# A change to a kernel

A Trainium2 kernel in raw Bass. Each change is traced through the code before it is run; then its result is given, and at the end why.

## The inputs

From the reference program:

~~~python
kernel_name = 'mk_decoder_preln_d1_seqx_r8_b2b85b'
~~~

The reference program's inputs, by name, type and shape:

~~~text
x: float32 [32, 56, 256]
ctx_2048: float32 [32, 1500, 256]
mask_BxS2_ik0: int32 [32, 1500]
L0_attn_W_kvd: float32 [256, 64]
L0_attn_b_kvd: float32 [64]
L0_attn_W_ku: float32 [64, 2048]
L0_attn_b_ku: float32 [2048]
L0_attn_W_vu: float32 [64, 2048]
L0_attn_b_vu: float32 [2048]
L0_attn_W_kr: float32 [64, 1024]
L0_attn_b_kr: float32 [1024]
L0_attn_W_qd: float32 [256, 192]
L0_attn_b_qd: float32 [192]
L0_attn_W_qu: float32 [192, 2048]
L0_attn_b_qu: float32 [2048]
L0_attn_W_qr: float32 [192, 1024]
L0_attn_b_qr: float32 [1024]
L0_attn_W_o: float32 [2048, 256]
L0_attn_b_o: float32 [256]
L0_xattn_Wq: float32 [256, 256]
L0_xattn_bq: float32 [256]
L0_xattn_Wk: float32 [256, 256]
L0_xattn_bk: float32 [256]
L0_xattn_Wv: float32 [256, 256]
L0_xattn_bv: float32 [256]
L0_xattn_Wo: float32 [256, 256]
L0_xattn_bo: float32 [256]
L0_xattn_ln_gamma: float32 [256]
L0_xattn_ln_beta: float32 [256]
L0_xattn_residual_scale: float32 []
L0_ffn_w_gating: float32 [2, 256, 1024]
L0_ffn_w_linear: float32 [1024, 256]
~~~

## The kernel

This version passes the check below. Parts that the changes do not touch are left out, as marked.

~~~python
from contextlib import ExitStack
import numpy as np
import concourse.bass as bass
from concourse import mybir
F32 = mybir.dt.float32
F32R = mybir.dt.float32r
BF16 = mybir.dt.bfloat16
FP8 = mybir.dt.float8e4
I32 = mybir.dt.int32
ACT = mybir.ActivationFunctionType
ALU = mybir.AluOpType
AX_X = mybir.AxisListType.X
P = 128
B, S, H = 32, 56, 256
KT = H // P
PAIRS = B // 2
T = 2 * S
SUP = 4
PPS = PAIRS // SUP
N = PPS * T
# ... lines 21 to 33 left out
CHUNKS = 3
CK = CL // CHUNKS
TPC = CK // TK
XD = H // NH
HPT = P // XD
QW = HPT * S
PR = 4
CLIP = 50.0
E_HI, E_LO = float(np.exp(np.float64(CLIP))), float(np.exp(np.float64(-CLIP)))
RS_MAX = 0.3
# ... lines 44 to 49 stand in the diff
        banks = ctx.enter_context(nc.psum_tensor("banks", [P, 8, 512], F32))
        bank = [banks[:, i, :] for i in range(8)]
        X = ctx.enter_context(nc.sbuf_tensor("X", [T, PAIRS, H], F32))
        ident = ctx.enter_context(nc.sbuf_tensor("ident", [P, P], F32))
        latent_attention(nc, d, (bank, X, None, ident, banks))
        MV3 = ctx.enter_context(nc.sbuf_tensor("MV3", [T, PAIRS, 2], F32))
        WG8 = ctx.enter_context(nc.sbuf_tensor("WG8", [P, 2 * KT * F], BF16))
        WL8 = ctx.enter_context(nc.sbuf_tensor("WL8", [P, FT * H], BF16))
        mem = (bank, X, (MV3, WG8, WL8), ident, banks)
        cross_attention(nc, d, mem)
        feed_forward(nc, d, mem, out)
def tools(nc, stack, tag):
    def sb(name, shape, dt=F32):
        return stack.enter_context(nc.sbuf_tensor(f"{tag}_{name}", shape, dt))
    def sem(name):
        return stack.enter_context(nc.semaphore(f"{tag}_{name}"))
# ... lines 66 to 73 left out
def norm_vector(nc, dve, n, rows):
# ... lines 75 to 80 left out
    nc.vector.tensor_scalar(n["var"][:, :], n["mv"][:, :, 1], EPS, None, ALU.add).then_inc(n["var_ready"], 1)
# ... lines 82 to 87 left out
def normalize(nc, n, out, rows, g):
    return nc.vector.tensor_scalar(out, rows[:, g, :], n["mv"][:, g, 0:1], n["rstd"][:, g:g + 1],
                                   ALU.subtract, ALU.mult)
def transpose_rows(nc, pe, XN, ident, bank, xn_ready, bank_read, turned):
    n = 0
    for s in range(SUP):
        pe.wait_ge(xn_ready, PPS * (s + 1))
        for kt in range(KT):
            if n >= 4:
                pe.wait_ge(bank_read, n - 3)
            for p in range(PPS):
                mm = nc.tensor.transpose(bank[n % 4][:, p * T:(p + 1) * T],
                                         XN[:, s * PPS + p, kt * P:(kt + 1) * P], ident[0:T, 0:T])
            mm.then_inc(turned, 1)
            n += 1
def transpose_copies(nc, act, XT, bank, bank_read, turned):
    for n in range(SUP * KT):
        s, kt = n // KT, n % KT
        act.wait_ge(turned, n + 1)
        nc.scalar.activation(XT[:, kt, s * N:(s + 1) * N], bank[n % 4][:, 0:N], ACT.Copy).then_inc(bank_read, 1)
def latent_attention(nc, d, mem):
    bank, X, ffm, ident, banks = mem
    with ExitStack() as stack:
        sb, sem = tools(nc, stack, "la")
# ... lines 112 to 132 left out
def fold_weights(nc, d, mem, la):
    bank, X, ffm, ident, banks = mem
    XT, WD, bD, Aq, AqS, U, BQ, CC, WKR, WKS, BKR, BQS, BKS, WVO, OB, COS, SIN, MASK = la
    ATTN_LOADS = 16
    with ExitStack() as stack:
        sb, sem = tools(nc, stack, "fw")
# ... lines 139 to 142 left out
        WO = sb("WO", [P, NH, H])
        BQU = sb("BQU", [P, NH])
        BVU = sb("BVU", [P, NH])
        BO = sb("BO", [T, H])
# ... lines 147 to 156 left out
        zeroed, ones_ready, prod_ready, bvb_ready = sem("zeroed"), sem("ones_ready"), sem("prod_ready"), sem("bvb_ready")
# ... lines 158 to 171 left out
        with nc.Block() as block:
            @block.sync
            def _(sp):
                sp.dma_start(X[:, :, :], d["x"].rearrange("(g t) h -> t g h", t=T)).then_inc(x_in, 16)
# ... lines 176 to 202 left out
            @block.gpsimd
            def _(pool):
                nc.gpsimd.memset(AW[1][:, :, :], 0.0).then_inc(zeroed, 1)
                nc.gpsimd.memset(U[1][:, :], 0.0).then_inc(zeroed, 1)
                nc.gpsimd.memset(KRW[:, :], 0.0).then_inc(zeroed, 1)
                nc.gpsimd.memset(ONES[:, :], 1.0).then_inc(ones_ready, 1)
                pool.wait_ge(qk_in, 16 * 3)
                nc.gpsimd.tensor_tensor(PROD[:, :], BQU[:, :], KUA[:, :, KVC], ALU.mult).then_inc(prod_ready, 1)
                pool.wait_ge(fold_in, 16 * 4)
                nc.gpsimd.tensor_copy(BVB[:, :, :], BVU[:, :].unsqueeze(2).to_broadcast([P, NH, T])).then_inc(bvb_ready, 1)
                pool.wait_ge(low_ready, 3)
                swap_halves(nc.gpsimd.tensor_copy, 1)
            @block.vector
            def _(dve):
                dve.wait_ge(x_in, 16)
                norm_vector(nc, dve, n1, X)
                for g in range(PAIRS):
                    normalize(nc, n1, XN[:, g, :], X, g).then_inc(xn_ready, 1)
                dve.wait_ge(small_done, 1)
                dve.wait_ge(attn_in, 16 * ATTN_LOADS)
                for b in range(2):
                    r, l = slice(b * RD, (b + 1) * RD), slice((1 - b) * RD, (2 - b) * RD)
                    nc.vector.tensor_copy(BQ[r, b::2], BQ2[r, :])
                    mm = nc.vector.tensor_copy(BQ[l, b::2], bank[6][l, 0:NH // 2])
                mm.then_inc(small_read, 1)
                dve.wait_ge(small_done, 2)
                nc.vector.tensor_copy(CC[:, :], bank[6][0:T, 0:NH]).then_inc(small_read, 1)
                for i in range(2):
                    dve.wait_ge(high_ready, i + 1)
                    nc.vector.tensor_tensor(Aq[1][i][:, :, :], AW[i][:, :, :], Aq[0][i][:, :, :], ALU.subtract).then_inc(low_ready, 1)
                dve.wait_ge(high_ready, 3)
                nc.vector.tensor_tensor(WKR[1][:, :], KRW[:, :], WKR[0][:, :], ALU.subtract).then_inc(low_ready, 1)
                dve.wait_ge(small_done, 3)
                nc.vector.tensor_tensor(OB[:, :], bank[7][0:T, 0:H], BO[:, :], ALU.add).then_inc(small_read, 1)
            @block.scalar
            def _(act):
                norm_scalar(nc, act, n1)
                act.wait_ge(zeroed, 3)
                for j in range(QUADS):
                    for i, rows in enumerate((P, QC - P)):
                        act.wait_ge(qa_done, 2 * j + i + 1)
                        a = bank[4 + i][0:rows, 0:4 * (KVC + 1)].rearrange("p (a b n) -> p a b n", a=2, b=2)
                        for b in range(2):
                            nc.scalar.activation(by_two[i][0:rows, 2 * j:2 * j + 2, b, (1 - b) * KVC:(2 - b) * KVC], a[:, :, b, 0:KVC], ACT.Copy)
                        nc.scalar.activation(U[i][0:rows, 4 * j:4 * j + 4].rearrange("p (a b) -> p a b", b=2), a[:, :, :, KVC], ACT.Copy).then_inc(qa_read, 1)
                transpose_copies(nc, act, XT, bank, bank_read, turned)
                act.wait_ge(qa_read, 2 * QUADS)
                act.wait_ge(attn_in, 16 * ATTN_LOADS)
                for i in range(2):
                    nc.scalar.activation(Aq[0][i][:, :, :], AW[i][:, :, :], ACT.Copy).then_inc(high_ready, 1)
                nc.scalar.activation(WKR[0][:, :], KRW[:, :], ACT.Copy).then_inc(high_ready, 1)
                act.wait_ge(high_ready, 3)
                swap_halves(lambda dst, src: nc.scalar.activation(dst, src, ACT.Copy), 0)
                for i in range(NH // 4):
                    act.wait_ge(vo_done, i + 1)
                    nc.scalar.activation(WVO[:, 2 * i:2 * i + 2, :],
                                         bank[i % 4][:, 0:2 * H].rearrange("p (a n) -> p a n", a=2), ACT.Copy).then_inc(vo_read, 1)
            @block.tensor
            def _(pe):
# ... lines 262 to 277 left out
                pe.wait_ge(prod_ready, 1)
# ... lines 279 to 286 left out
                pe.wait_ge(bank_read, SUP * KT)
# ... lines 288 to 294 left out
def latent_loop(nc, mem, la):
    bank, X, ffm, ident, banks = mem
# ... lines 297 to 306 left out
    with ExitStack() as stack:
        sb, sem = tools(nc, stack, "ll")
# ... lines 309 to 345 left out
        def by_seq(table, rows):
            return table[rows, :].unsqueeze(1).to_broadcast([rows.stop - rows.start, NR // S, S])
# ... lines 348 to 351 left out
        with nc.Block() as block:
            @block.tensor
            def _(pe):
# ... lines 355 to 371 left out
                def project_latents(r, par, first):
                    for m in range(2):
                        await_bank(r, C_TILES + m, first)
                        for kt in range(KT):
                            mm = nc.tensor.matmul(bank[m][:, 0:NR], WD[:, kt, m * P:(m + 1) * P],
                                                  XT[:, kt, bass.ds(r * NR, NR)], start=(kt == 0), stop=(kt == KT - 1))
# ... lines 378 to 421 left out
                def output(u, p):
                    pe.wait_ge(z_ready, u + 1)
                    for m in range(NH // 2):
                        mm = nc.tensor.matmul(bank[O_BANK][0:T, 0:H], ZZ[p][:, m, :], WVO[:, m, :],
                                              start=(m == 0), stop=(m == NH // 2 - 1))
                    mm.then_inc(o_done, 1)
# ... lines 428 to 478 left out
            def _(act):
# ... lines 480 to 485 left out
                def turned(u, k):
                    act.wait_ge(t_done, u + 1)
                    nc.scalar.activation(PT[k % 2][:, :, :], heads(bank[T_BANK][0:T, 0:4 * T]), ACT.Copy).then_inc(pt_ready, 1)
# ... lines 489 to 494 left out
                def round_(r, par, project, attend, older):
# ... lines 496 to 503 left out
                    for k in range(UNITS):
                        u = (r - 1) * UNITS + k
                        if project:
                            if k % 2 == 0:
                                act.wait_ge(c_read, r * 4 + 4)
                                b, a = (k // 2) % 2, k // 4
                                nc.scalar.activation(K[par][latent_rows(b), 8 * a + b:8 * a + 8:2, :],
                                                     C[1][P - KVC:P, :].unsqueeze(1).to_broadcast([KVC, 4, NR]), ACT.Copy).then_inc(kabs_ready, 1)
# ... lines 512 to 527 left out
            def _(dve):
# ... lines 529 to 533 left out
                def sines(r, k, kind, dst, bias):
                    at = place(k, kind)
                    dve.wait_ge(tile_done, r * READS + at - 1)
                    nc.vector.scalar_tensor_tensor(out=seqs(dst), in0=seqs(bank[at % 4][:, 0:NR]), scalar=bias[:, k:k + 1],
                                                   in1=by_seq(SIN, slice(0, P)), op0=ALU.add, op1=ALU.mult).then_inc(tile_read, 1)
                def mask(u, k):
                    dve.wait_ge(s_done, u + 1)
                    nc.vector.tensor_tensor(SC[k % 2][:, :, :], heads(bank[S_BANK][0:T, 0:4 * T]),
                                            MASK[:, :].unsqueeze(1).to_broadcast([T, 4, T]), ALU.add).then_inc(s_masked, 1)
# ... lines 543 to 567 left out
                def round_(r, par, project, attend, older):
# ... lines 569 to 573 left out
                    for k in range(UNITS):
# ... lines 575 to 580 left out
                        if project and k == 1:
# ... lines 582 to 584 left out
                            nc.vector.tensor_tensor(CQ[par][:, :, :], bank[CONSTS % 4][0:T, 0:PPR * NH].rearrange("t (p h) -> t p h", p=PPR),
                                                    CC[:, :].unsqueeze(1).to_broadcast([T, PPR, NH]), ALU.add).then_inc(tile_read, 1)
# ... lines 587 to 598 left out
                        if project:
                            if k == 1:
                                dve.wait_ge(tile_read, r * READS + CONSTS - 1)
                                nc.vector.tensor_scalar(CQS[par][:, :, :], CQ[par][:, :, :], A_SCALE, None, ALU.mult).then_inc(cqs_ready, 1)
# ... lines 603 to 622 left out
            def _(pool):
                def probabilities(u, k):
                    pool.wait_ge(rsum_ready, u + 1)
                    nc.gpsimd.tensor_tensor(PN[k % 2][:, :, :], PE_[k % 2][:, :, :], RI[k % 2][:, :].unsqueeze(2).to_broadcast([T, 4, T]),
                                            ALU.mult).then_inc(pn_ready, 1)
                def add_sines(dst, k, src, before):
                    for q in range(2):
# ... lines 630 to 633 left out
                        nc.gpsimd.tensor_tensor(dst[rows, h, :], dst[rows, h, :], src[k % 2][rows, :], ALU.add).then_inc(rope_ready, 1)
# ... lines 635 to 658 left out
def cross_attention(nc, d, mem):
    bank, X, ffm, ident, banks = mem
    with ExitStack() as stack:
        sb, sem = tools(nc, stack, "xa")
        WO = sb("WO", [P, KT, H])
        WK, WV = ([sb(f"{w}{part}", [P, KT, H], F32R) for part in ("high", "low")] for w in ("WK", "WV"))
        bq, bk, bv = (sb(b, [P, KT]) for b in ("bq", "bk", "bv"))
        BO = sb("BO", [T, H])
        RS = sb("RS", [T, 1])
        GAM, BET = sb("GAM", [T, H]), sb("BET", [T, H])
        QT = [sb(f"QT{part}", [P, KT, B * S], F32R) for part in ("high", "low")]
        D8 = sb("D8", [P, HPT])
        D4 = sb("D4", [P, 4])
        SCL = sb("SCL", [TK, B * TILES])
        BIA = sb("BIA", [TK, B * TILES])
# ... lines 674 to 680 left out
def cross_queries(nc, d, mem, xa, bq, CTX, CH0):
    bank, X, ffm, ident, banks = mem
    WK, WV, WO, bk, bv, BO, RS, GAM, BET, QT, D8, D4, SCL, BIA = xa
    with ExitStack() as stack:
        sb, sem = tools(nc, stack, "xq")
# ... lines 686 to 693 left out
        _MV3, WG8, WL8 = ffm
# ... lines 695 to 704 left out
        with nc.Block() as block:
            @block.sync
            def _(sp):
                for tile, name in ((WQ, "Wq"), (WK0, "Wk"), (WV0, "Wv"), (WO, "Wo")):
                    sp.dma_start(tile[:, :, :], d[name].rearrange("(k p) n -> p k n", p=P)).then_inc(w_in, 16)
                for tile, name in ((bq, "bq"), (bk, "bk"), (bv, "bv"), (BO0, "bo"), (RS0, "rs"), (D8, "diag8"), (D4, "diag4"),
                                   (GAM, "gamma"), (BET, "beta")):
                    sp.dma_start(tile[:, :], d[name]).then_inc(w_in, 16)
                sp.dma_start(MI[:, :], d["mask"]).then_inc(mask_in, 16)
                sp.dma_start(WR[:, :].rearrange("p (a n) -> p a n", a=2 * KT), d["w_gating"].rearrange("g (k p) n -> p (g k) n", p=P)).then_inc(ff_in, 16)
                sp.dma_start(WL[:, :].rearrange("p (m n) -> p m n", m=FT), d["w_linear"].rearrange("(m p) n -> p m n", p=P)).then_inc(ff_in, 16)
                sp.dma_start(CTX[:, :, :], d["ctxT"][0, :, :].rearrange("(k p) n -> p k n", p=P)).then_inc(ctx_in, 16)
                sp.wait_ge(w_in, 16 * 13)
            @block.vector
            def _(dve):
                def clamp_chunk(c):
# ... lines 721 to 723 left out
                    nc.vector.tensor_scalar(CF[c][:, :], HF[c][:, :], FP8_MAX / 2, -FP8_MAX / 2, ALU.min, ALU.max).then_inc(wq_clamped, 1)
                def finish_chunk(c):
                    _src, dst, at = chunks[c]
                    dve.wait_ge(wq_rest, c + 1)
                    nc.vector.scalar_tensor_tensor(out=dst[:, at], in0=DF[c][:, :], scalar=2.0, in1=TF[c][:, :],
                                                   op0=ALU.mult, op1=ALU.add).then_inc(wq_ready, 1)
                norm_vector(nc, dve, n2, X)
                for g in range(PAIRS):
                    normalize(nc, n2, XN[:, g, :], X, g).then_inc(xn_ready, 1)
# ... lines 733 to 735 left out
                nc.vector.tensor_scalar(BO[:, :], BO0[:, :], RS[:, 0:1], None, ALU.mult).then_inc(rs_step, 1)
                for n in range(SUP * KT):
# ... lines 738 to 740 left out
                    nc.vector.scalar_tensor_tensor(out=QT[1][:, m, at], in0=bank[4 + n % 4][:, 0:N], scalar=bq[:, m:m + 1],
                                                   in1=QT[0][:, m, at], op0=ALU.add, op1=ALU.subtract).then_inc(q_read, 1)
# ... lines 743 to 750 left out
            @block.gpsimd
            def _(pool):
                pool.wait_ge(mask_in, 16)
                nc.gpsimd.tensor_copy(MF[:, :], MI[:, :]).then_inc(mask_step, 1)
                pool.wait_ge(mask_step, 1)
                nc.gpsimd.tensor_scalar(AT[:, :], MF[:, :], 0.5, None, ALU.is_gt).then_inc(mask_step, 1)
                pool.wait_ge(mask_step, 2)
                nc.gpsimd.tensor_scalar(SCL[:, :], AT[:, :], 1.0 / float(np.sqrt(XD)), None, ALU.mult).then_inc(mask_step, 1)
                nc.gpsimd.tensor_scalar(BIA[:, :], AT[:, :], CLIP, -CLIP, ALU.mult, ALU.add).then_inc(mask_step, 1)
                for i, (parts, whole) in enumerate(((WK, WK0), (WV, WV0))):
                    pool.wait_ge(high_ready, i + 1)
                    nc.gpsimd.tensor_tensor(parts[1][:, :, :], whole[:, :, :], parts[0][:, :, :], ALU.subtract).then_inc(low_ready, 1)
                for c in range(len(chunks)):
                    pool.wait_ge(wq_clamped, c + 1)
                    nc.gpsimd.tensor_tensor(DF[c][:, :], HF[c][:, :], CF[c][:, :], ALU.subtract).then_inc(wq_rest, 1)
            @block.scalar
            def _(act):
                act.wait_ge(w_in, 16 * 13)
                for parts, whole in ((WK, WK0), (WV, WV0)):
                    nc.scalar.activation(parts[0][:, :, :], whole[:, :, :], ACT.Copy).then_inc(high_ready, 1)
                norm_scalar(nc, act, n2)
                transpose_copies(nc, act, XT, bank, bank_read, turned)
                for n in range(SUP * KT):
                    s, m = n // KT, n % KT
                    act.wait_ge(q_done, n + 1)
                    nc.scalar.activation(QT[0][:, m, s * N:(s + 1) * N], bank[4 + n % 4][:, 0:N], ACT.Identity,
                                         bias=bq[:, m:m + 1]).then_inc(q_high, 1)
                    if n == 0:
                        act.wait_ge(ff_in, 32)
                    if n < len(chunks):
                        src, _dst, at = chunks[n]
                        nc.scalar.activation(HF[n][:, :], src[:, at], ACT.Copy, scale=0.5, saturate=False).then_inc(wq_half, 1)
                act.wait_ge(ctx_in, 16)
                for i in range(CHUNKS * KT):
                    nc.scalar.activation(context_piece(CH0, i), context_piece(CTX, i), ACT.Copy).then_inc(ctx_high, 1)
            @block.tensor
            def _(pe):
                transpose_rows(nc, pe, XN, ident, bank, xn_ready, bank_read, turned)
                pe.wait_ge(w_in, 16 * 13)
                for n in range(SUP * KT):
                    s, m = n // KT, n % KT
                    pe.wait_ge(bank_read, KT * (s + 1))
                    if n >= 4:
                        pe.wait_ge(q_read, n - 3)
                    for kt in range(KT):
                        mm = nc.tensor.matmul(bank[4 + n % 4][:, 0:N], WQ[:, kt, m * P:(m + 1) * P], XT[:, kt, s * N:(s + 1) * N],
                                              start=(kt == 0), stop=(kt == KT - 1))
                    mm.then_inc(q_done, 1)
def cross_loop(nc, d, mem, xa, CTX, CH0):
    bank, X, ffm, ident, banks = mem
    WK, WV, WO, bk, bv, BO, RS, GAM, BET, QT, D8, D4, SCL, BIA = xa
# ... lines 802 to 805 left out
    with ExitStack() as stack:
        sb, sem = tools(nc, stack, "xl")
# ... lines 808 to 814 left out
        SCB = [sb(f"SCB{i}", [TK, TILES]) for i in range(2)]
        BIB = [sb(f"BIB{i}", [TK, TILES]) for i in range(2)]
# ... lines 817 to 848 left out
        with nc.Block() as block:
            @block.sync
            def _(sp):
                def load(b):
                    return sp.dma_start(CTX[:, :, :], d["ctxT"][bass.ds(b, 1), :, :].rearrange("b (k p) n -> p (b k) n", p=P))
                def pair(g, first, last):
                    for j in range(2):
                        b = g * 2 + j + 1
                        if not (last and j == 1):
                            sp.wait_ge(ctx_low, b * KS)
                            load(b).then_inc(ctx_in, 16)
                pairs(sp, pair)
            @block.gpsimd
            def _(pool):
                nc.gpsimd.memset(ONES[:, :], 1.0).then_inc(ones_ready, 1)
                def add_delta(g):
                    pool.wait_ge(dn_ready, g + 1)
                    nc.gpsimd.tensor_tensor(DL[:, :], DL[:, :], GAM[:, :], ALU.mult).then_inc(affine, 1)
                    pool.wait_ge(affine, g * 2 + 1)
                    nc.gpsimd.tensor_tensor(DL[:, :], DL[:, :], BET[:, :], ALU.add).then_inc(affine, 1)
                    pool.wait_ge(affine, g * 2 + 2)
                    xg = X[:, bass.ds(g, 1), :]
                    nc.gpsimd.tensor_tensor(xg, xg, DL[:, :].unsqueeze(1), ALU.add).then_inc(x_added, 1)
                def pair(g, first, last):
                    for j in range(2):
# ... lines 874 to 877 left out
                        for part in range(2):
                            for kt in range(KT):
                                mm = nc.gpsimd.tensor_tensor(
                                    QB[j][part][:, kt, :, :], QT[part][:, kt, bass.ds(g * T + j * S, S)].unsqueeze(1).to_broadcast([P, HPT, S]),
                                    D8[:, :].unsqueeze(2).to_broadcast([P, HPT, S]), ALU.mult)
                        mm.then_inc(qb_ready, 1)
                        at = bass.ds(g * 2 * TILES + j * TILES, TILES)
# ... lines 885 to 890 left out
            @block.tensor
            def _(pe):
# ... lines 893 to 973 left out
            @block.scalar
            def _(act):
                def delta_rstd(g):
# ... lines 977 to 979 left out
                    nc.scalar.activation(DR_[:, :], DLN[:, :], ACT.Exp, scale=-0.5).then_inc(dn_rstd, 1)
                def high_piece(b, j, i):
                    return nc.scalar.activation(context_piece(CH[j], i), context_piece(CTX, i), ACT.Copy).then_inc(ctx_high, 1)
                def pair(g, first, last):
                    for j in range(2):
# ... lines 985 to 991 left out
                        for t in range(TILES):
                            n = g * 2 * TILES + j * TILES + t
                            act.wait_ge(v_done, n + 1)
                            nc.scalar.activation(V[t % PR][:, :], bank[KV_BANK[t % 2]][0:TK, 0:H], ACT.Copy).then_inc(v_ready, 1)
# ... lines 996 to 1003 left out
                            nc.scalar.activation(PB[t % PR][:, :, :], banks[0:TK, sb0:sb0 + KT, 0:QW], ACT.Exp,
                                                 scale=SCB[j][:, t:t + 1], bias=BIB[j][:, t:t + 1]).then_inc(exp_done, 1)
# ... lines 1006 to 1014 left out
            @block.vector
            def _(dve):
                def clip_and_sum(b, j, n, t):
# ... lines 1018 to 1020 left out
                    if t >= 1:
# ... lines 1022 to 1025 left out
                        nc.vector.tensor_tensor(ACC[j][:, :, :], prev[:, :, :], pt, ALU.add).then_inc(summed, 1)
                diag4 = D4[:, :].unsqueeze(2).to_broadcast([P, 4, S])
                def read_output(b):
                    dve.wait_ge(den_done, b + 1)
                    src = bank[O_BANK][:, 0:KT * 4 * S].rearrange("p (k h s) -> p k h s", k=KT, h=4)
                    for kt in range(KT):
                        mm = nc.vector.tensor_tensor(OM[:, kt, :, :], src[:, kt, :, :], diag4, ALU.mult)
                    mm.then_inc(o_read, 1)
                def normalize_output(b, j):
                    src = bank[D_BANK][:, 0:KT * 4 * S].rearrange("p (k h s) -> p k h s", k=KT, h=4)
                    for kt in range(KT):
                        mm = nc.vector.tensor_tensor(DM[:, kt, :, :], src[:, kt, :, :], diag4, ALU.mult)
                    mm.then_inc(d_read, 1)
                    dve.wait_ge(o_read, b + 1)
                    nc.vector.tensor_reduce(OR[:, :, :], OM[:, :, :, :].rearrange("p k h s -> p k s h"), AX_X, ALU.add).then_inc(post, 1)
                    dve.wait_ge(d_read, b + 1)
                    nc.vector.tensor_reduce(DR[:, :, :], DM[:, :, :, :].rearrange("p k h s -> p k s h"), AX_X, ALU.add).then_inc(post, 1)
                    dve.wait_ge(post, b * POST + 2)
                    nc.vector.scalar_tensor_tensor(out=DE[:, :, :], in0=DR[:, :, :], scalar=1e-8, in1=DR[:, :, :],
                                                   op0=ALU.mult, op1=ALU.add).then_inc(post, 1)
# ... lines 1046 to 1048 left out
                    nc.vector.tensor_tensor(CR[:, :, :], OR[:, :, :], RD_[:, :, :], ALU.mult).then_inc(post, 1)
                    dve.wait_ge(post, b * POST + 5)
                    nc.vector.tensor_tensor(CN[:, :, j * S:(j + 1) * S], CR[:, :, :], bv[:, :].unsqueeze(2).to_broadcast([P, KT, S]),
                                            ALU.add).then_inc(cn_ready, 1)
                    nc.vector.tensor_scalar(RD_[:, 0, 0:1], CR[:, 0, 0:1], 0.0, None, ALU.mult).then_inc(post, 1)
                def read_delta(g):
                    dve.wait_ge(delta_done, g + 1)
                    nc.vector.scalar_tensor_tensor(out=DL[:, :], in0=bank[D_BANK][0:T, 0:H], scalar=RS[:, 0:1], in1=BO[:, :],
                                                   op0=ALU.mult, op1=ALU.add).then_inc(delta_ready, 1)
# ... lines 1058 to 1060 left out
                def delta_step(g, i):
                    if i == 0:
                        nc.vector.bn_stats(DS[:, :], DL[:, :]).then_inc(dn_stats, 1)
                    elif i == 1:
                        nc.vector.bn_aggr(DMV[:, :], DS[:, :]).then_inc(dn_aggregated, 1)
                    elif i == 2:
                        nc.vector.tensor_scalar(DV[:, :], DMV[:, 1:2], EPS, None, ALU.add).then_inc(dn_var, 1)
                    elif i == 3:
                        nc.vector.tensor_scalar(DL[:, :], DL[:, :], DMV[:, 0:1], DR_[:, 0:1], ALU.subtract, ALU.mult).then_inc(dn_ready, 1)
                    elif i == 4:
                        nc.vector.bn_stats(NS[:, :].unsqueeze(1), X[:, bass.ds(g, 1), :]).then_inc(n3_stats, 1)
                    elif i == 5:
# ... lines 1073 to 1080 stand in the diff
                    for j in range(2):
                        b = g * 2 + j
                        n0 = g * 2 * TILES + j * TILES
                        before = not (first and j == 0)
                        for i in range(KS):
                            c, m = i // KT, i % KT
                            if before and i in (0, 2):
                                t = TILES - LAG + i // 2
                                clip_and_sum(b - 1, 1 - j, n0 - TILES + t, t)
                            dve.wait_ge(kh_ready, b * KS + i + 1)
                            at = slice(c * CK, (c + 1) * CK)
                            nc.vector.scalar_tensor_tensor(out=KW[:, m, at], in0=bank[KV_BANK[m]][:, 0:CK], scalar=bk[:, m:m + 1],
                                                           in1=KH[:, m, at], op0=ALU.add, op1=ALU.subtract).then_inc(k_ready, 1)
                        if before:
                            read_output(b - 1)
                        for t in range(TILES - LAG):
                            step = {(0, 6): 0, (0, 7): 1, (0, 8): 2, (1, 0): 3, (1, 3): 4, (1, 4): 5, (1, 5): 6}.get((j, t))
                            if step is not None and not first:
                                await_step(g - 1, step)
                            clip_and_sum(b, j, n0 + t, t)
                            if t == 0 and before:
                                normalize_output(b - 1, 1 - j)
                            if t == 5 and j == 0 and not first:
                                read_delta(g - 1)
                            if step is not None and not first:
                                delta_step(g - 1, step)
# ... lines 1107 to 1113 stand in the diff
                read_output(B - 1)
                normalize_output(B - 1, 1)
                read_delta(PAIRS - 1)
                for step in range(DELTA_STEPS):
                    await_step(PAIRS - 1, step)
                    delta_step(PAIRS - 1, step)
def feed_forward(nc, d, mem, out):
    bank, X, ffm, ident, banks = mem
    with ExitStack() as stack:
        sb, sem = tools(nc, stack, "ff")
        MV3, WG8, WL8 = ffm
        IDB = sb("IDB", [P, P], BF16)
        XB = sb("XB", [P, KT, B * S], BF16)
        XQ = sb("XQ", [T, PAIRS, H], BF16)
        X8 = sb("X8", [T, PAIRS, H], FP8)
# ... lines 1129 to 1131 left out
        with nc.Block() as block:
            @block.scalar
            def _(act):
                act.wait_ge(var_ready, 1)
                nc.scalar.activation(sd[:, :], var[:, :], ACT.Sqrt).then_inc(sd_ready, 1)
                nc.scalar.activation(IDB[:, :], ident[:, :], ACT.Copy).then_inc(id_ready, 1)
                for n in range(SUP * KT):
                    s, kt = n // KT, n % KT
                    act.wait_ge(turned, n + 1)
                    nc.scalar.activation(XB[:, kt, s * N:(s + 1) * N], bank[n % 4][:, 0:N // 2].bitcast(BF16), ACT.Copy).then_inc(bank_read, 1)
            @block.vector
            def _(dve):
                nc.vector.tensor_scalar(var[:, :], MV3[:, :, 1], EPS, None, ALU.add).then_inc(var_ready, 1)
                dve.wait_ge(sd_ready, 1)
                nc.vector.reciprocal(rstd[:, :], sd[:, :]).then_inc(rstd_ready, 1)
                dve.wait_ge(rstd_ready, 1)
                for g in range(PAIRS):
                    nc.vector.tensor_scalar(X8[:, g, :], X[:, g, :], MV3[:, g, 0:1], rstd[:, g:g + 1],
                                            ALU.subtract, ALU.mult, saturate=False).then_inc(x8_ready, 1)
                    if g % PPS == PPS - 1:
                        at = slice(g - PPS + 1, g + 1)
                        dve.wait_ge(x8_ready, g + 1)
                        nc.vector.tensor_copy(XQ[:, at, :], X8[:, at, :]).then_inc(xq_ready, 1)
            @block.tensor
            def _(pe):
                pe.wait_ge(id_ready, 1)
                n = 0
                for s in range(SUP):
                    pe.wait_ge(xq_ready, s + 1)
                    for kt in range(KT):
                        if n >= 4:
                            pe.wait_ge(bank_read, n - 3)
                        dst = bank[n % 4][:, 0:N // 2].bitcast(BF16)
                        for p in range(PPS):
                            mm = nc.tensor.transpose(dst[:, p * T:(p + 1) * T], XQ[:, s * PPS + p, kt * P:(kt + 1) * P],
                                                     IDB[0:T, 0:T])
                        mm.then_inc(turned, 1)
                        n += 1
        G = [sb(f"G{i}", [P, N], BF16) for i in range(2)]
        GV = [sb(f"GV{i}", [P, N], BF16) for i in range(2)]
# ... lines 1172 to 1263 stand in the diff
                    for p in range(PPS):
                        sp.wait_ge(r_ready, it * PPS + p + 1)
                        sp.dma_start(out[bass.ds((it * PPS + p) * T, T), :], R[p][:, :]).then_inc(stored[p], 16)
                for p in range(PPS):
                    sp.wait_ge(stored[p], 16 * SUP)
def tables():
    freq = (np.float32(1.0) / np.power(np.float32(10000.0), np.arange(0, RD, 2, dtype=np.float32) / np.float32(RD))).astype(np.float32)
    ang = np.arange(S, dtype=np.float32)[None, :] * freq[:, None]
    cos, sin = np.cos(ang).astype(np.float32), np.sin(ang).astype(np.float32)
# ... lines 1273 to 1318 left out
~~~

## The check

Each version is built for the chip and then run in the instruction-level simulator with its race detector on. The run must end, and the outputs must be finite and agree with the reference within bounds. A version can fail by a data race, a semaphore race, a deadlock, NaN or inf, wrong values, a read of memory that it has not written, or a refusal by the build. The simulator fills memory that was never written with NaN and refuses most reads of bytes that still belong to an earlier tile.

## Change 1, to the kernel above

~~~diff
--- before.py
+++ after.py
@@ -44,6 +44,7 @@
 F = 1024
 FT = F // P
 FP8_MAX = 240.0
+OUT_AT = 4
 WCH = 1024
 def build(nc, d, out):
     with ExitStack() as ctx:
@@ -1073,8 +1074,8 @@
                         nc.vector.bn_aggr(NMV[:, :], NS[:, :]).then_inc(n3_aggregated, 1)
                     else:
                         nc.vector.tensor_copy(MV3[:, bass.ds(g, 1), :], NMV[:, :].unsqueeze(1)).then_inc(n3_kept, 1)
-                def low_piece(b, j, i):
-                    if not (isinstance(b, int) and b == 0):
+                def low_piece(b, j, i, made=False):
+                    if not made:
                         dve.wait_ge(ctx_high, (b - 1) * KS + i + 1)
                     nc.vector.tensor_tensor(context_piece(CW[j], i), context_piece(CTX, i), context_piece(CH[j], i), ALU.subtract).then_inc(ctx_low, 1)
                 def pair(g, first, last):
@@ -1107,7 +1108,7 @@
                             if piece_at(t) is not None and not (last and j == 1):
                                 low_piece(b + 1, 1 - j, piece_at(t))
                 for i in range(KS):
-                    low_piece(0, 0, i)
+                    low_piece(0, 0, i, made=True)
                 pairs(dve, pair)
                 for t in range(TILES - LAG, TILES):
                     clip_and_sum(B - 1, 1, (B - 1) * TILES + t, t)
@@ -1172,92 +1173,116 @@
         UP = [sb(f"UP{i}", [P, N], BF16) for i in range(2)]
         PR_ = [sb(f"PR{i}", [P, N], BF16) for i in range(2)]
         H8 = [sb(f"H8{i}", [P, N], FP8) for i in range(2)]
-        T8 = [sb(f"T8{i}", [P, N], FP8) for i in range(2)]
+        T8 = [sb(f"T8{i}", [P, N], FP8) for i in range(4)]
         C8 = [sb(f"C8{i}", [P, N], BF16) for i in range(2)]
-        U8 = [sb(f"U8{i}", [P, N], BF16) for i in range(2)]
-        A8 = sb("A8", [P, FT, N], BF16)
+        D8 = [sb(f"D8{i}", [P, N], BF16) for i in range(2)]
+        A8 = [sb(f"A8{i}", [P, FT, N], BF16) for i in range(2)]
         Y = [sb(f"Y{i}", [T, H], BF16) for i in range(2)]
         R = [sb(f"R{i}", [T, H]) for i in range(PPS)]
-        gu_done, gate_ready, gv_ready, up_ready, prod_ready, half_ready = (
-            sem(s) for s in ("gu_done", "gate_ready", "gv_ready", "up_ready", "prod_ready", "half_ready"))
-        q_step, a_ready, y_done, y_ready, r_ready = (sem(s) for s in ("q_step", "a_ready", "y_done", "y_ready", "r_ready"))
+        gu_done, gate_ready, gv_ready, prod_ready, t_ready, half_ready = (
+            sem(s) for s in ("gu_done", "gate_ready", "gv_ready", "prod_ready", "t_ready", "half_ready"))
+        up_ready = [sem(f"up_ready{i}") for i in range(2)]
+        clamped, rest_ready, a_ready, y_done, y_ready, r_ready = (
+            sem(s) for s in ("clamped", "rest_ready", "a_ready", "y_done", "y_ready", "r_ready"))
         stored = [sem(f"stored{p}") for p in range(PPS)]
+        UNITS_ = SUP * FT
+        def up_on_scalar(n):
+            return n % 2 == 1
         with nc.Block() as block:
             @block.tensor
             def _(pe):
-                for it in range(SUP):
+                def output(g):
+                    it, p = g // PPS, g % PPS
+                    pe.wait_ge(a_ready, it * FT + FT)
+                    if g >= 2:
+                        pe.wait_ge(y_ready, g - 1)
                     for m in range(FT):
-                        if m >= 2:
-                            pe.wait_ge(gate_ready, it * FT + m - 1)
-                            pe.wait_ge(up_ready, it * FT + m - 1)
-                        else:
-                            pe.wait_ge(a_ready, it * FT)
-                        for a in range(2):
-                            for kt in range(KT):
-                                w = WG8[:, ((a * KT + kt) * F + m * P):((a * KT + kt) * F + (m + 1) * P)]
-                                mm = nc.tensor.matmul(bank[2 * (m % 2) + a][:, 0:N], w, XB[:, kt, bass.ds(it * N, N)],
-                                                      start=(kt == 0), stop=(kt == KT - 1))
-                        mm.then_inc(gu_done, 1)
-                    pe.wait_ge(a_ready, it * FT + FT)
-                    for p in range(PPS):
-                        if p >= 2:
-                            pe.wait_ge(y_ready, it * PPS + p - 1)
-                        else:
-                            pe.wait_ge(y_ready, it * PPS)
-                        for m in range(FT):
-                            mm = nc.tensor.matmul(bank[4 + p % 2][0:T, 0:H], A8[:, m, p * T:(p + 1) * T], WL8[:, m * H:(m + 1) * H],
-                                                  start=(m == 0), stop=(m == FT - 1))
-                        mm.then_inc(y_done, 1)
+                        mm = nc.tensor.matmul(bank[6 + g % 2][0:T, 0:H], A8[it % 2][:, m, p * T:(p + 1) * T], WL8[:, m * H:(m + 1) * H],
+                                              start=(m == 0), stop=(m == FT - 1))
+                    mm.then_inc(y_done, 1)
+                for n in range(UNITS_):
+                    it, m = n // FT, n % FT
+                    if n >= 3:
+                        pe.wait_ge(gate_ready, n - 2)
+                        pe.wait_ge(up_ready[(n - 3) % 2], (n - 3) // 2 + 1)
+                    for a in range(2):
+                        for kt in range(KT):
+                            w = WG8[:, ((a * KT + kt) * F + m * P):((a * KT + kt) * F + (m + 1) * P)]
+                            mm = nc.tensor.matmul(bank[2 * (n % 3) + a][:, 0:N], w, XB[:, kt, it * N:(it + 1) * N],
+                                                  start=(kt == 0), stop=(kt == KT - 1))
+                    mm.then_inc(gu_done, 1)
+                    if it and m >= OUT_AT:
+                        output((it - 1) * PPS + m - OUT_AT)
+                for p in range(PPS):
+                    output((SUP - 1) * PPS + p)
             @block.scalar
             def _(act):
-                for it in range(SUP):
-                    for k in range(FT + 1):
-                        if k < FT:
-                            i = k % 2
-                            act.wait_ge(gu_done, it * FT + k + 1)
-                            nc.scalar.activation(G[i][:, :], bank[2 * i][:, 0:N], ACT.Copy).then_inc(gate_ready, 1)
-                            act.wait_ge(gate_ready, it * FT + k + 1)
-                            if k >= 2:
-                                act.wait_ge(prod_ready, it * FT + k - 1)
-                            nc.scalar.activation(GV[i][:, :], G[i][:, :], ACT.Gelu_apprx_tanh).then_inc(gv_ready, 1)
-                        if k >= 1:
-                            u = k - 1
-                            act.wait_ge(prod_ready, it * FT + u + 1)
-                            if u >= 2:
-                                act.wait_ge(a_ready, it * FT + u - 1)
-                            nc.scalar.activation(H8[u % 2][:, :], PR_[u % 2][:, :], ACT.Copy, scale=0.5, saturate=False).then_inc(half_ready, 1)
+                for n in range(UNITS_ + 2):
+                    if n < UNITS_:
+                        i = n % 2
+                        act.wait_ge(gu_done, n + 1)
+                        nc.scalar.activation(G[i][:, :], bank[2 * (n % 3)][:, 0:N], ACT.Copy).then_inc(gate_ready, 1)
+                        if up_on_scalar(n):
+                            if n >= 2:
+                                act.wait_ge(prod_ready, n - 1)
+                            nc.scalar.activation(UP[i][:, :], bank[2 * (n % 3) + 1][:, 0:N], ACT.Copy).then_inc(up_ready[i], 1)
+                        act.wait_ge(gate_ready, n + 1)
+                        if n >= 2:
+                            act.wait_ge(prod_ready, n - 1)
+                        nc.scalar.activation(GV[i][:, :], G[i][:, :], ACT.Gelu_apprx_tanh).then_inc(gv_ready, 1)
+                    if n >= 2:
+                        u = n - 2
+                        act.wait_ge(prod_ready, u + 1)
+                        if u >= 2:
+                            act.wait_ge(rest_ready, u - 1)
+                        nc.scalar.activation(H8[u % 2][:, :], PR_[u % 2][:, :], ACT.Copy, scale=0.5, saturate=False).then_inc(half_ready, 1)
+            @block.gpsimd
+            def _(pool):
+                for u in range(UNITS_):
+                    i = u % 2
+                    pool.wait_ge(clamped, u + 1)
+                    if u >= 2:
+                        pool.wait_ge(a_ready, u - 1)
+                    nc.gpsimd.tensor_tensor(D8[i][:, :], H8[i][:, :], C8[i][:, :], ALU.subtract).then_inc(rest_ready, 1)
             @block.vector
             def _(dve):
-                for it in range(SUP):
-                    for k in range(FT + 1):
-                        if k < FT:
-                            i = k % 2
-                            dve.wait_ge(gu_done, it * FT + k + 1)
-                            nc.vector.tensor_copy(UP[i][:, :], bank[2 * i + 1][:, 0:N]).then_inc(up_ready, 1)
-                            dve.wait_ge(up_ready, it * FT + k + 1)
-                            dve.wait_ge(gv_ready, it * FT + k + 1)
-                            nc.vector.tensor_tensor(PR_[i][:, :], GV[i][:, :], UP[i][:, :], ALU.mult).then_inc(prod_ready, 1)
-                        if k >= 1:
-                            u = k - 1
-                            i = u % 2
-                            nc.vector.tensor_scalar(T8[i][:, :], PR_[i][:, :], FP8_MAX, -FP8_MAX, ALU.min, ALU.max, saturate=False).then_inc(q_step, 1)
-                            dve.wait_ge(half_ready, it * FT + u + 1)
-                            nc.vector.tensor_scalar(C8[i][:, :], H8[i][:, :], FP8_MAX / 2, -FP8_MAX / 2, ALU.min, ALU.max).then_inc(q_step, 1)
-                            dve.wait_ge(q_step, it * 3 * FT + 3 * u + 2)
-                            nc.vector.scalar_tensor_tensor(out=U8[i][:, :], in0=C8[i][:, :], scalar=-2.0, in1=T8[i][:, :],
-                                                           op0=ALU.mult, op1=ALU.add).then_inc(q_step, 1)
-                            dve.wait_ge(q_step, it * 3 * FT + 3 * u + 3)
-                            if u == 0:
-                                dve.wait_ge(y_done, it * PPS)
-                            nc.vector.scalar_tensor_tensor(out=A8[:, u, :], in0=H8[i][:, :], scalar=2.0, in1=U8[i][:, :],
-                                                           op0=ALU.mult, op1=ALU.add).then_inc(a_ready, 1)
-                    for p in range(PPS):
-                        dve.wait_ge(y_done, it * PPS + p + 1)
-                        nc.vector.tensor_copy(Y[p % 2][:, :], bank[4 + p % 2][0:T, 0:H]).then_inc(y_ready, 1)
-                        dve.wait_ge(y_ready, it * PPS + p + 1)
+                def finish(u):
+                    if u >= 2 * FT:
+                        dve.wait_ge(y_done, (u // FT - 1) * PPS)
+                    dve.wait_ge(rest_ready, u + 1)
+                    nc.vector.scalar_tensor_tensor(out=A8[(u // FT) % 2][:, u % FT, :], in0=D8[u % 2][:, :], scalar=2.0, in1=T8[u % 4][:, :],
+                                                   op0=ALU.mult, op1=ALU.add).then_inc(a_ready, 1)
+                def add_output(g):
+                    it, p = g // PPS, g % PPS
+                    dve.wait_ge(y_done, g + 1)
+                    nc.vector.tensor_copy(Y[g % 2][:, :], bank[6 + g % 2][0:T, 0:H]).then_inc(y_ready, 1)
+                    dve.wait_ge(y_ready, g + 1)
+                    if it:
                         dve.wait_ge(stored[p], it * 16)
-                        nc.vector.tensor_tensor(R[p][:, :].unsqueeze(1), X[:, bass.ds(it * PPS + p, 1), :], Y[p % 2][:, :].unsqueeze(1),
-                                                ALU.add).then_inc(r_ready, 1)
+                    nc.vector.tensor_tensor(R[p][:, :], X[:, g, :], Y[g % 2][:, :], ALU.add).then_inc(r_ready, 1)
+                for n in range(UNITS_ + 4):
+                    if n < UNITS_:
+                        i = n % 2
+                        if not up_on_scalar(n):
+                            dve.wait_ge(gu_done, n + 1)
+                            nc.vector.tensor_copy(UP[i][:, :], bank[2 * (n % 3) + 1][:, 0:N]).then_inc(up_ready[i], 1)
+                    if 2 <= n < UNITS_ + 2:
+                        u = n - 2
+                        dve.wait_ge(half_ready, u + 1)
+                        nc.vector.tensor_scalar(C8[u % 2][:, :], H8[u % 2][:, :], FP8_MAX / 2, -FP8_MAX / 2, ALU.min, ALU.max).then_inc(clamped, 1)
+                    if n < UNITS_:
+                        dve.wait_ge(up_ready[i], n // 2 + 1)
+                        dve.wait_ge(gv_ready, n + 1)
+                        nc.vector.tensor_tensor(PR_[i][:, :], GV[i][:, :], UP[i][:, :], ALU.mult).then_inc(prod_ready, 1)
+                        dve.wait_ge(prod_ready, n + 1)
+                        nc.vector.tensor_scalar(T8[n % 4][:, :], PR_[i][:, :], FP8_MAX, -FP8_MAX, ALU.min, ALU.max, saturate=False).then_inc(t_ready, 1)
+                    if 3 <= n < UNITS_ + 3:
+                        finish(n - 3)
+                    it, m = (n - 1) // FT, (n - 1) % FT
+                    if 1 <= it < SUP and m >= OUT_AT:
+                        add_output((it - 1) * PPS + m - OUT_AT)
+                for p in range(PPS):
+                    add_output((SUP - 1) * PPS + p)
             @block.sync
             def _(sp):
                 for it in range(SUP):
~~~

### Trace

1. Hunks in order.
   - `OUT_AT = 4` is a new constant.
   - `low_piece` takes `made` in place of the test on `b`, and the three-chunk loop before `pairs` passes `made=True`. It touches `CW`, `CTX`, `CH`, `ctx_high`, `ctx_low`.
   - Feed-forward buffers: `T8` grows to four, `U8` becomes `D8`, `A8` becomes two. `up_ready` becomes two semaphores. `q_step` goes; `t_ready`, `clamped`, `rest_ready` come.
   - PE: units n = 0..31 use bank pairs 2*(n%3). Outputs move to banks 6 and 7, and each tile's outputs are spread into the next tile.
   - ACT: odd up-copies are added, and the half step lags by two.
   - Pool: new, writes `D8`.
   - DVE: reordered with `finish` and `add_output`. The sync queue is unchanged.

2. `low_piece`. The old test skipped the wait only for an integer b of 0, which is the loop before `pairs`. Inside `pair` the call passes `b + 1`, at least 1, so the wait was kept there and still is. Both forms emit the same instructions.

3. Sizes: N = 4*112 = 448, FT = 8, UNITS_ = 32. Growth per partition is 7168 B for `A8` and 896 B for two `T8`. The printed feed-forward tensors and the long-lived X, WG8 and WL8 come to well under 100 KiB, so space is not in question. N fp32 is 1792 B, within one 2 KiB bank. The names `D80`, `A80`, `T83` are distinct from `X8`. Lines 1129 to 1131 are left out, but a name clash has no printed support.

4. PE on the gate/up banks. Units 0, 1 and 2 take banks 0/1, 2/3 and 4/5 without a wait; the transposes in banks 0 to 3 belong to the previous Block. Unit 3 waits `gate_ready` 1 and `up_ready[0]` 1, which is unit 0. Unit 16 waits `gate_ready` 14 and `up_ready[1]` 7: odd units 1..13 are seven, so unit 13 is read. Unit 31 waits 29 and `up_ready[0]` 15: even units 0..28 are fifteen. Both readers of the old pair are covered before the rewrite, so no bank is shared by two engines at once. Banks 6 and 7 never meet the others.

5. Can a mixed count meet an `up_ready` wait? `up_ready[0]` is incremented only by DVE (`if not up_on_scalar(n)`), `up_ready[1]` only by ACT. Each wait names one increment. Splitting the semaphore is what makes this single-valued.

6. ACT buffers. `UP[1]` at n waits `prod_ready` n-1, so the product of n-2 has read it. `GV[i]` has the same wait. `G[i]` at n overwrites what gelu n-2 reads. Is that ordered? In iteration n-1 ACT waits `gate_ready` n, met by the copy of n-1, which is queued behind gelu n-2; the Trainium skill's PSUM page calls the ScalarE queue strict FIFO. Ordered. `H8[u%2]` waits `rest_ready` u-1: Pool finished u-2, and Pool itself waited `clamped` u-1, so DVE's read is over too.

7. DVE buffers. `PR_[i]` at n comes after `half_ready` n-1, so half n-2 has read it; DVE's own T8 read of n-2 lies before product n-1, whose `prod_ready` n was awaited. `C8[u%2]` at iteration u+2 follows `finish(u-2)` at iteration u+1, which waited `rest_ready` u-1, so Pool has read the old C8. `UP[0]` at n follows the wait on `prod_ready` n-1.

8. `t_ready` is never waited on. Does `finish(u)` read `T8[u%4]` unready? T8 of u is written at iteration u; at u+1 the product is awaited, and at u+2 the clamp is issued, whose `clamped` u+1 gates Pool, whose `rest_ready` u+1 gates `finish(u)` at u+3. The Trainium skill's VectorE page warns that back-to-back read-after-write is unsafe, and says one intervening op or a semaphore removes it. Here there are several ops and a round trip. Rewriting: T8 at n overwrites what `finish(n-4)` read at iteration n-1; product n is queued behind that and awaited (`prod_ready` n+1). Four slots suffice.

9. Pool. `D8[i]` waits `a_ready` u-1, meaning `finish(u-2)` has read it. H8 is ready because `clamped` follows `half_ready`. Operands are SBUF fp8 and bf16, no PSUM; each core works on its own partitions, so the cross-core warning does not bite. The VectorE port is only a block, not a fault.

10. Arithmetic. Old: 2*H8 + (T8 - 2*C8). New: 2*(H8 - C8) + T8. For |PR| up to 240, C8 equals H8 and A8 = T8. For PR = 400: T8 = 240, H8 = 200 or its fp8 neighbour 208 or 192, C8 = 120, D8 about 80, result 2*H8. The differences are multiples of 8 or 16, exact in bf16. An overflowing H8 behaves as it did in the old sum. Values hold.

11. `A8[it % 2]`. `finish(16)` waits `y_done` (2-1)*4 = 4: outputs 0..3 of tile 0 have read slot 0. `finish(24)` waits 8, outputs of tile 1. PE `output(g)` waits `a_ready` it*8+8: output 0 waits 8, output 12 waits 32. Right counts.

12. Deadlock on outputs. PE runs output 0 after unit 12 and needs `finish(7)`, at DVE iteration 10, which needs only unit 10. Output 2 after unit 14 needs `y_ready` 1 from `add_output(0)`: it sits at n = 13 (n-1 = 12, m = 4) and needs units up to 13. Output 3 after unit 15 needs `y_ready` 2 at n = 14. `finish(16)` at n = 19 needs output 3, issued after unit 15. At the end n = 32 does `add_output(11)`, matched by PE after unit 31; `finish(31)` falls at n = 34, inside 36; then outputs 12..15 alternate with the tail. Output 14 needs `y_ready` 13, the tail's first. n = 0 gives it = -1, skipped.

13. Deadlock in the short ring. DVE n needs `half_ready` n-1, made at ACT n after gelu n, which needs product n-2, DVE iteration n-2. That half needs `rest_ready` n-3, from clamp n-4 at DVE n-2 and `finish(n-6)` at DVE n-3. `finish(n-3)` needs clamp n-3 at DVE n-1. Every arrow points back. ACT ends at n = 33 with half 31, which DVE n = 33 clamps.

14. Stores. `R[p]` for it >= 1 waits `stored[p]` it*16, one DMA in flight per semaphore. `r_ready` counts g+1, as the sync queue expects. `Y[g%2]` is rewritten after `y_ready` g was awaited, behind the add of g-2. Bank 6+g%2 is rewritten after `y_ready` g-1, the copy of g-2.

15. Weighing: no fault remains. The riskiest access is `finish` reading `T8[u % 4]` with no wait on `t_ready`; it is closed by `dve.wait_ge(rest_ready, u + 1)` through `clamped`, an increment queued after the T8 write. The remaining doubt is an unseen line. The forecast is a pass.

Verdict before the run: it passes the check (chance of passing: 88 in 100).

### Result

The version passed the check.

## Why change 1 passed

A near version failed with a data race:

~~~text
RaceCondition: Single-core race (core 0)
READ(ff_T80) without proper synchronization with prior op WRITE(ff_T80) which is DVE instruction #2611, but this READ is only synchronized with DVE instructions through #2610.
Prior Instruction I-9631 : DVE TensorScalarPtr wait:S[ff_prod_ready]>=4 out=[dt.float8e4@ff_T80_set:[[448, 128], [1, 448]]] in=[dt.bfloat16@ff_PR1_set:[[448, 128], [1, 448]], 240, -240] op0=AluOpType.min reverse0=False op1=AluOpType.max reverse1=False apply_transpose=False is_tensor_scalar_addr=False is_scalar_tensor_tensor=False is_tensor_tensor_scan=False negate_second_output=False  update:S[ff_t_ready]++1
[cut]
~~~

From that version to this one (the hunks that bear on the fault; 2 others are left out):

~~~diff
--- before.py
+++ after.py
@@ -1174,5 +1174,5 @@
         PR_ = [sb(f"PR{i}", [P, N], BF16) for i in range(2)]
         H8 = [sb(f"H8{i}", [P, N], FP8) for i in range(2)]
-        T8 = [sb(f"T8{i}", [P, N], FP8) for i in range(3)]
+        T8 = [sb(f"T8{i}", [P, N], FP8) for i in range(4)]
         C8 = [sb(f"C8{i}", [P, N], BF16) for i in range(2)]
         D8 = [sb(f"D8{i}", [P, N], BF16) for i in range(2)]
@@ -1250,14 +1251,14 @@
                         dve.wait_ge(y_done, (u // FT - 1) * PPS)
                     dve.wait_ge(rest_ready, u + 1)
-                    nc.vector.scalar_tensor_tensor(out=A8[(u // FT) % 2][:, u % FT, :], in0=D8[u % 2][:, :], scalar=2.0, in1=T8[u % 3][:, :],
+                    nc.vector.scalar_tensor_tensor(out=A8[(u // FT) % 2][:, u % FT, :], in0=D8[u % 2][:, :], scalar=2.0, in1=T8[u % 4][:, :],
                                                    op0=ALU.mult, op1=ALU.add).then_inc(a_ready, 1)
-                def add_output(it):
-                    for p in range(PPS):
-                        dve.wait_ge(y_done, it * PPS + p + 1)
-                        nc.vector.tensor_copy(Y[p % 2][:, :], bank[6 + p % 2][0:T, 0:H]).then_inc(y_ready, 1)
-                        dve.wait_ge(y_ready, it * PPS + p + 1)
-                        if it:
-                            dve.wait_ge(stored[p], it * 16)
-                        nc.vector.tensor_tensor(R[p][:, :], X[:, it * PPS + p, :], Y[p % 2][:, :], ALU.add).then_inc(r_ready, 1)
+                def add_output(g):
+                    it, p = g // PPS, g % PPS
+                    dve.wait_ge(y_done, g + 1)
+                    nc.vector.tensor_copy(Y[g % 2][:, :], bank[6 + g % 2][0:T, 0:H]).then_inc(y_ready, 1)
+                    dve.wait_ge(y_ready, g + 1)
+                    if it:
+                        dve.wait_ge(stored[p], it * 16)
+                    nc.vector.tensor_tensor(R[p][:, :], X[:, g, :], Y[g % 2][:, :], ALU.add).then_inc(r_ready, 1)
                 for n in range(UNITS_ + 4):
                     if n < UNITS_:
@@ -1275,10 +1276,12 @@
                         nc.vector.tensor_tensor(PR_[i][:, :], GV[i][:, :], UP[i][:, :], ALU.mult).then_inc(prod_ready, 1)
                         dve.wait_ge(prod_ready, n + 1)
-                        nc.vector.tensor_scalar(T8[n % 3][:, :], PR_[i][:, :], FP8_MAX, -FP8_MAX, ALU.min, ALU.max, saturate=False).then_inc(t_ready, 1)
+                        nc.vector.tensor_scalar(T8[n % 4][:, :], PR_[i][:, :], FP8_MAX, -FP8_MAX, ALU.min, ALU.max, saturate=False).then_inc(t_ready, 1)
                     if 3 <= n < UNITS_ + 3:
                         finish(n - 3)
-                    if n >= FT and n % FT == FT - 2 and n < UNITS_:
-                        add_output(n // FT - 1)
-                add_output(SUP - 1)
+                    it, m = (n - 1) // FT, (n - 1) % FT
+                    if 1 <= it < SUP and m >= OUT_AT:
+                        add_output((it - 1) * PPS + m - OUT_AT)
+                for p in range(PPS):
+                    add_output((SUP - 1) * PPS + p)
             @block.sync
             def _(sp):
~~~

The most exposed place is slot reuse in `T8`. DVE iteration n writes `T8[n % 4]` and then calls `finish(n - 3)`, so the slots of units n-3 to n must be distinct: four. `sb(f"T8{i}", [P, N], FP8) for i in range(4)` provides them, and `T8[u % 4]` reads the matching one. At n = 3 the write goes to slot 3 and `finish(0)` reads slot 0. Slot 0 is rewritten at n = 4, after `finish(0)`, behind a product whose `prod_ready` was awaited.

The near version had `range(3)`, `T8[n % 3]` and `T8[u % 3]`. At n = 3 the write went to slot 0, just before `finish(0)` read it. The message names that write: `ff_T80`, input `ff_PR1`, `wait:S[ff_prod_ready]>=4`, which is n = 3, DVE #2611. The reader is not named; it is likely `finish(0)`. It was synchronized only through #2610, since nothing waits on `t_ready`. It was unordered, and by the code it would also take unit 3's value for unit 0 (chip effect not run).

The slot rule comes from the code; the message supplies the missing wait. For the passing version, the round trip over `clamped` and `rest_ready` orders the T8 write of u before `finish(u)`.

The trace in hindsight. Step 8 decided it: it counted the overwrite against `finish(n-4)` and closed with "Four slots suffice", the exact point where three slots fail. Step 15 ranked the missing `t_ready` wait as the riskiest access and closed it through `rest_ready`; the near run shows that a read with no such round trip is indeed reported.

The waits for units 16 and 31, the `y_done` counts of 4 and 8, the output order up to `add_output(11)`, and the 7168 B and 896 B of growth all recount correctly. Step 3 rested on left-out lines 1129 to 1131 for name clashes; the passed build settles that.

To carry over. When a consumer on the same engine is moved several loop iterations behind its producer, count the slots from the write to the delayed read within one iteration, including the write that comes just before the read, and check which awaited semaphore orders each pair.
